# A change to a kernel

A Trainium2 kernel in raw Bass. Each change is traced through the code before it is run; then its result is given, and at the end why.

## The inputs

From the reference program:

~~~python
kernel_name = 'mk_macaron_d1_jaxref_r8_966d9e'
~~~

The reference program's inputs, by name, type and shape:

~~~text
L0_attn_hidden_states: float32 [16, 256, 128]
L0_attn_Wq: float32 [128, 128]
L0_attn_Wk: float32 [128, 128]
L0_attn_Wv: float32 [128, 128]
L0_attn_Wb: float32 [128, 4]
L0_attn_conv_q_w: float32 [128, 4]
L0_attn_conv_k_w: float32 [128, 4]
L0_attn_conv_v_w: float32 [128, 4]
L0_attn_ms_w3: float32 [128, 3]
L0_attn_ms_w15: float32 [128, 15]
L0_attn_ms_w31: float32 [128, 31]
L0_attn_kernel_mix_w: float32 [96, 32]
L0_attn_channel_mixer_w: float32 [128, 128]
L0_attn_fusion_w1: float32 [140, 256]
L0_attn_fusion_b1: float32 [256]
L0_attn_fusion_w2: float32 [256, 12]
L0_attn_fusion_b2: float32 [12]
L0_attn_o_norm_w: float32 [32]
L0_attn_Wo: float32 [128, 128]
L0_ffn_gate_w: float32 [8, 128]
L0_ffn_wi_gate: float32 [8, 512, 128]
L0_ffn_wi_up: float32 [8, 512, 128]
L0_ffn_wo: float32 [8, 128, 512]
~~~

## The kernel

This version passes the check below. Parts that the changes do not touch are left out, as marked.

~~~python
from contextlib import ExitStack
import numpy as np
import concourse.bass as bass
from concourse import mybir
F32 = mybir.dt.float32
F32R = mybir.dt.float32r
BF16 = mybir.dt.bfloat16
U32 = mybir.dt.uint32
ALU = mybir.AluOpType
ACT = mybir.ActivationFunctionType
AX = mybir.AxisListType
P = 128
# ... lines 13 to 33 left out
PASSES = 2 + NEAR
GRP = 8
# ... lines 36 to 98 left out
class Raw:
    def __init__(self, m):
# ... lines 101 to 103 left out
        self.mixT = m.sb("mixT", [P, 3 * D])
# ... lines 105 to 110 left out
        self.part = m.sb("part", [P, NEAR + 3, D])
# ... lines 112 to 114 left out
        self.blank = m.sb("blank", [P, SLOTS // P // CLEARS * ROW])
# ... lines 116 to 126 left out
    def mix_loads(self, io):
        return [(self.mixT[DH * h:DH * h + DH, 3 * DH * h:3 * DH * h + 3 * DH], io.mixT) for h in range(H)]
    def mix(self, pe, k, bank):
        for i in range(3):
            mm = pe.transpose(bank[:, i * D:i * D + D], self.mixT[:, i * D:i * D + D], k.const[:, C_ID:C_ID + P])
# ... lines 132 to 256 left out
def route(nc, io, keep, raw):
    k = keep
    with ExitStack() as ctx:
# ... lines 260 to 297 left out
        def _(sp):
# ... lines 299 to 309 left out
            clear(sp, io.queue, CLEARS, raw.blank, cleared)
# ... lines 311 to 317 left out
            sp.dma_start(io.rows[SLOTS:SLOTS + 1, :], raw.blank[0:1, 0:D]).then_inc(later, 16)
            sp.dma_start(io.table[0:1, :], raw.blank[0:1, 0:ROW]).then_inc(k.tabled, 16)
# ... lines 320 to 438 left out
        def _(act):
            def root(g):
                if g:
                    act.wait_ge(squared, g)
                    act.activation(std[:, own(g)], spread[:, own(g)], ACT.Sqrt, bias=k.eps[:, 0:1],
                                   scale=1.0 / D).then_inc(rooted, 1)
                else:
                    act.wait_ge(varied, 1)
                    act.activation(std[:, own(g)], mv[:, :, 1], ACT.Sqrt, bias=k.eps[:, 0:1]).then_inc(rooted, 1)
# ... lines 448 to 464 left out
            act.activation(ratio[:, 0:3], k.eps[:], ACT.Sqrt)
            keep(0)
            root(0)
            keep(1)
            keep(2)
            normalise(0)
            squares(1)
            root(1)
            keep(3)
            squares(2)
            root(2)
            normalise(1)
            squares(3)
            root(3)
            normalise(2)
            normalise(3)
            act.wait_ge(gapped, 1)
            act.activation(ratio[:], gap[:], ACT.Exp).then_inc(powered, 1)
        @block.tensor
        def _(pe):
            def turn(g):
                pe.wait_ge(xgot[g], 16)
                for n in range(2):
                    behind(pe, evac, 2 * g + n - 1 if g else 0)
                    for j in range(4):
                        mm = pe.transpose(ptr[:, n, j * P:j * P + P], k.x[:, g * GRP + n * 4 + j, :],
                                          k.const[:, C_ID:C_ID + P])
                    mm.then_inc(turned, 1)
            def score(g):
                if not g:
                    pe.wait_ge(centred, 1)
                pe.wait_ge(evac, 2 * g + 2)
                behind(pe, ranked, g - 1)
                for j in range(GRP):
                    mm = pe.matmul(plog[g % 2][:, j * (E + 1):(j + 1) * (E + 1)], xT[:, j * P:j * P + P], k.gate[:],
                                   start=True, stop=True)
                mm.then_inc(scored, 1)
            def count(g):
                pe.wait_ge(counted, g + 1)
                flat = hot[:].rearrange("p a b c -> p a (b c)")
                pe.matmul(ppos[:, 0:GRP * TOPK * E], k.upper[:], flat, start=True, stop=False)
                for j in range(GRP - 1):
                    pe.matmul(ppos[:, (j + 1) * TOPK * E:GRP * TOPK * E], k.ones[:],
                              bc(flat[:, j:j + 1, :], [P, GRP - 1 - j, TOPK * E]), start=False, stop=False)
                pe.matmul(ppos[:, 0:GRP * TOPK * E], k.ones[:], bc(seen[g % 2][:], [P, GRP, TOPK * E]),
                          start=False, stop=True).then_inc(placed, 1)
            def list_spots(g):
                pe.wait_ge(marked, g + 1)
                for j in range(GRP):
                    at = g * GRP + j
                    mm = pe.matmul(plist[:, 0:2 * NL], by_lane[:, j, :], spots[:, j, :, :].rearrange("p t a -> p (t a)"),
                                   start=(at == 0), stop=(at == NT - 1))
                mm.then_inc(listed, 1)
            pe.wait_ge(warmed, 1)
            for _ in range(24):
                pe.matmul(pidle[:, 0:2 * P], warm[:, 0:P], warm[:], start=True, stop=True)
            pe.wait_ge(cgot, 48)
            pe.matmul(plist[:, 0:E], tri[:, P:2 * P], k.gate[:, 0:E], start=True, stop=True).then_inc(summed, 1)
            keep_clock(pe, k, pidle, 4)
            for g in range(2):
                turn(g)
                keep_clock(pe, k, pidle, 4)
                score(g)
            turn(2)
            count(0)
            score(2)
            keep_clock(pe, k, pidle, 4)
            count(1)
            turn(3)
            keep_clock(pe, k, pidle, 6)
            list_spots(0)
            score(3)
            keep_clock(pe, k, pidle, 6)
            list_spots(1)
            count(2)
            keep_clock(pe, k, pidle, 12)
            list_spots(2)
            count(3)
            keep_clock(pe, k, pidle, 10)
            list_spots(3)
            pe.wait_ge(mgot, 16 * H)
            raw.mix(pe, k, pbase).then_inc(based, 1)
            keep_clock(pe, k, pidle, 18)
        @block.gpsimd
        def _(pool):
            pool.memset(raw.blank[:], 0.0).then_inc(wiped, 1)
            pool.memset(raw.mixT[:], 0.0).then_inc(wiped, 1)
            pool.memset(raw.w1s[:], 0.0).then_inc(wiped, 1)
            pool.memset(raw.w1t[:], 0.0).then_inc(wiped, 1)
            pool.wait_ge(cleared, 16 * CLEARS)
            for j in range(EARLY):
                if j % GRP == 0:
                    pool.wait_ge(normed, j // GRP + 1)
                    pool.wait_ge(slotted, j // GRP + 1)
                scatter(pool, k, io, j, k.queued[0])
            pool.wait_ge(indexed, 1)
            pool.wait_ge(k.tabled, 16 * (NGRP + 1))
            pick_rows(pool, io.table, k, 0, first_rows(k, ROW), 0, OPEN_TILES, k.first)
        return range(chain.num, listed.num + 1)
def first_rows(k, width):
    return k.first_rows[:, 0:CT * width].rearrange("p (s d) -> p s d", d=width)
def keep_clock(pe, k, bank, count):
    ident = k.const[:, C_ID:C_ID + P].bitcast(BF16)
    for _ in range(count):
        pe.matmul(bank[:, 0:2 * P], ident[:, 0:P], ident, start=True, stop=True)
def clear_part(sp, table, n, blank, done):
    flat = table.rearrange("(p r) d -> p (r d)", p=P)
    step = blank.shape[1]
    end = min((n + 1) * step, flat.shape[1])
    sp.dma_start(flat[:, n * step:end], blank[:, 0:end - n * step]).then_inc(done, 16)
def clear(sp, table, parts, blank, done):
    flat = table.rearrange("(p r) d -> p (r d)", p=P)
    size = flat.shape[1] // parts
    for n in range(parts):
        sp.dma_start(flat[:, n * size:(n + 1) * size], blank[:, 0:size]).then_inc(done, 16)
def load_expert(sp, io, w, e, got):
    sp.dma_start(w[:].rearrange("p a b -> p (a b)"), io.wexp[bass.ds(e * P, P), :]).then_inc(got, 16)
def experts(nc, io, keep, name, raw=None, spent=None):
    k = keep
    with ExitStack() as ctx:
        m = Memory(nc, ctx)
        sem = lambda s: m.sem(f"{name}_{s}")
        sb = lambda s, shape, dt=F32: m.sb(f"{name}_{s}", shape, dt)
        w = [k.w, sb("expert1", [P, 3, F])]
        width = ROW if raw else WIDE
        xs = [first_rows(k, width)] + [sb(f"xs{i}", [P, CT, width])[:] for i in range(1, NX)]
        token = sb("token", [P, TOPK * E, CT], U32)
        factor = None if raw else sb("factor", [P, TOPK * E, CT])
        xhi, xlo = ([sb(f"x{n}{i}", [P, CAP], F32R) for i in range(2)] for n in ("hi", "lo"))
        whi, wlo = ([sb(f"w{n}{i}", [P, 2, F], F32R) for i in range(2)] for n in ("hi", "lo"))
        sg = [sb(f"sg{i}", [P, HALF]) for i in range(2)]
        hid = [sb(f"hid{i}", [P, FT, CAP]) for i in range(2)]
        NR = 4
        rows = [sb(f"rows{i}", [P, CT, D]) for i in range(NR)]
        pt, po = m.ps(f"{name}_pt", [P, 2, 512]), m.ps(f"{name}_po", [P, 2, 512])
        pg = [m.ps(f"{name}_pg{i}", [P, 512]) for i in range(2)]
        pu = [m.ps(f"{name}_pu{i}", [P, 512]) for i in range(2)]
        wgot, dgot = [sem(f"wgot{i}") for i in range(2)], [sem(f"dgot{i}") for i in range(2)]
        xgot = [sem(f"xgot{i}") for i in range(NX)]
        picked = k.picked
        turned, evac, gued, silued, hidden = sem("turned"), sem("evac"), sem("gued"), sem("silued"), sem("hidden")
        rounded, wsplit, xsplit = sem("rounded"), sem("wsplit"), sem("xsplit")
        if raw:
            folded, blanked, emptied = sem("folded"), sem("blanked"), sem("emptied")
        downed, rready, indexed = sem("downed"), sem("rready"), sem("indexed")
        stored = [[sem(f"stored{i}") for i in range(NR)], k.delivered] if raw else k.stored
        first = k.first if raw else [sem(f"opened{i}") for i in range(2)]
        FIRST_PART = OPEN_TILES * P
        queued = k.queued[0 if raw else 1]
        block = ctx.enter_context(nc.Block(no_gpsimd_drain=True))
        NQ = TOPK * E
        NB = 2 * FT
        DOWN_AT = (2, 3, 4, 5, 6)
        ROWS_AT = lambda q: (2, 4) if q else (6, 7)
        TURN_AT = lambda q: 1 if q else 5
        REST_AT = 1
        SPLIT_AT = (3, 5)
        EVAC_AT = (3, 4, 5, 6, 7)
        LAST = NQ - 1
        LINE_PARTS = 4
        LINED = E if raw else 1
        SENT_WITH = (0, 0, 0, 1, 3, 3, 3, 4)
        FETCHED_WITH = (3, 3, 3, 3, 3, 1, 0, 0)
        BY_TOKEN = (1,) if raw else (0, 1)
        PLAIN = 0
        def rows_of(q):
            return xs[q % NX]
        def picked_in(buffer, end):
            return len([p for p in range(1, end) if p % NX == buffer])
# ... lines 634 to 659 left out
        def _(sp):
# ... lines 661 to 699 left out
            for q in range(NQ):
# ... lines 701 to 708 left out
                if raw and q == 2:
                    clear(sp, io.token, 2, raw.blank, blanked)
                if raw and E - 1 > q >= E - 1 - LINE_PARTS:
                    clear_part(sp, io.line, q - E + 1 + LINE_PARTS, raw.blank, emptied)
# ... lines 713 to 864 left out
        def _(pool):
# ... lines 866 to 874 left out
            def keep_tiles(begin, end):
                for tile in range(begin, end):
# ... lines 877 to 882 left out
                    put = deliver if raw else replace if q < E else add_up
                    put(pool, io, token[:, q, s:s + 1], rows[q % NR][:, s, :], stored[q // E][q % NR])
# ... lines 885 to 927 left out
        part = prod[:, 0:shape[1] * shape[2]].rearrange("p (i c) -> p i c", i=shape[1])
# ... lines 929 to 932 left out
def attention(nc, io, keep, spent):
    k = keep
    UNITS, TURNS, TERMS = 6, 8, 3
    QUARTERS, QN = 4, NCH // 4
    KEYS, VALUES = 4 * TERMS * TAPS + 2 * TERMS, 2 * TERMS * TAPS
    SCALES = TERMS * PASSES
# ... lines 939 to 941 left out
    with ExitStack() as ctx:
# ... lines 943 to 1018 left out
        solved, ukept, wkept = sem("solved"), sem("ukept"), sem("wkept")
# ... lines 1020 to 1046 left out
        @block.sync
        def _(sp):
            sp.sem_clear(spent)
            rows = io.token.rearrange("(n p) d -> p n d", p=P)
            sp.dma_start(second[:, 0:OWN, :], rows[:, 0:OWN, :]).then_inc(opened, 16)
            sp.dma_start(second[:, OWN:GRP, :], rows[:, OWN:GRP, :]).then_inc(loaded[0], 16)
            sp.wait_ge(opened, 16)
            sp.wait_ge(loaded[0], 16)
            for a in range(2, NGRP):
                own = slice(a * GRP, (a + 1) * GRP)
                sp.dma_start(k.xn[:, own, 0:D], rows[:, own, :]).then_inc(loaded[1], 16)
            sp.wait_ge(combined, 1)
            sp.dma_start(second, rows[:, GRP:2 * GRP, :]).then_inc(loaded[0], 16)
            out = io.out[0:NTOK, :].rearrange("(n p) d -> p n d", p=P)
            sp.dma_start(io.out[NTOK:, :].rearrange("(n p) d -> p n d", p=P), bc(k.const[:, 0:D].unsqueeze(1), [P, 2 * CT, D])).then_inc(k.written, 16)
            def keep_x(g):
                own = slice(g * GRP, (g + 1) * GRP)
                sp.wait_ge(added, 2 * g + 2)
                sp.dma_start(out[:, own, :], k.x[:, own, :]).then_inc(k.written, 16)
            for a in range(NGRP):
                if a >= 2:
                    keep_x(a - 2)
                if a == NGRP - 1:
                    sp.wait_ge(loaded[1], 16 * (NGRP - 2))
                    sp.wait_ge(combined, NGRP)
                    load_expert(sp, io, k.w, 0, loaded[1])
                for half in range(HALVES):
                    behind(sp, zdone, 6 * a + 3 * half - 1)
                    for done, part, stack in ((vhigh, vhi, shi), (vlow, vlo, slo)):
                        sp.wait_ge(done, 2 * a + 2)
                        for r in range(ROWS):
                            at = LAGS - 1 - NEAR - r + half * P
                            sp.dma_start(stack[r * DH:r * DH + DH, :, :].bitcast(F32),
                                         part[0:DH, :, at:at + P].bitcast(F32)).then_inc(shifted, 16)
            for g in range(NGRP - 2, NGRP):
                keep_x(g)
            sp.wait_ge(loaded[1], 16 * (NGRP - 1))
            sp.wait_ge(shifted, 16 * 2 * ROWS * HALVES * NGRP)
        @block.gpsimd
        def _(pool):
            def fetch(a, first=0, last=GRP):
                behind(pool, combined, a)
                for j in range(first, last):
                    gather(pool, io.rows, k.slot[:, a * GRP + j, 0:1], second[:, j, :], k.fetched)
            def in_read(g, n):
                pool.wait_ge(outs, NCH * g + n + 1)
            def in_step(g, n):
                pool.wait_ge(updated if n < NCH - 1 else outs, (7 * g + n + 1) if n < NCH - 1 else 8 * g + NCH)
            def put(r, first, last):
                pool.wait_ge(rnormed, r + 1)
                pool.wait_ge(shared, r + 1)
                pool.wait_ge(slotted, r + 1)
                for n in range(first, last):
                    tile = r * GRP + n % GRP
                    if n < GRP:
                        scatter(pool, k, io, tile, k.queued[1])
                    else:
                        line_up(pool, k, io, tile)
            def invert(a):
                steps = Steps(pool, subchain, blanks(a) - 1)
                pool.wait_ge(ksummed, a + 1)
                steps.done(pool.memset(inv[:], 0.0))
                pool.wait_ge(factored, a + 1)
                if not a:
                    substitute(pool, steps.done, nmat, inv, prod, 0, CHUNK - 1, SPLIT)
                    assert steps.n == FIRST_STEPS
                    pool.sem_inc(inverted, 1)
                    return
                for j in range(CHUNK - 1):
                    substitute(pool, steps.done, nmat, inv, prod, j, j + 1)
                    if a >= 2 and j in PUT_AT:
                        put(a - 2, PUT_AT.index(j), PUT_AT.index(j) + 1)
                assert steps.n == INVERT_STEPS
                pool.sem_inc(inverted, 1)
            def fetch_all(a):
                g = a - 2
                fetch(a, 0, 2)
                in_read(g, 0)
                fetch(a, 2, 4)
                in_step(g, 0)
                fetch(a, 4, 6)
                in_step(g, 1)
                fetch(a, 6, 8)
            PUT_AT = (8, 12, 16, 20, 24, 28)
            BEGUN = len(PUT_AT)
            invert(0)
            fetch_all(2)
            invert(1)
            fetch_all(3)
            invert(2)
            for r in range(2):
                put(r, BEGUN, GRP)
                for j in range(4):
                    in_read(r + 2, j)
                    put(r, GRP + 2 * j, GRP + 2 * j + 1)
                    in_step(r + 2, j)
                    put(r, GRP + 2 * j + 1, GRP + 2 * j + 2)
                if not r:
                    invert(3)
            in_step(3, 5)
            put(2, 0, 1)
            in_read(3, 6)
            put(2, 1, 2)
            in_step(3, 6)
            put(2, 2, 3)
            in_read(3, 7)
            put(2, 3, 4)
            for j in range(4):
                pool.wait_ge(hidden, 4 * (NGRP - 1) + j + 1)
                put(2, 2 * j + 4, 2 * j + 6)
            for j in range(2):
                pool.wait_ge(oturned, 2 * (NGRP - 1) + j + 1)
                put(2, 2 * j + 12, 2 * j + 14)
            last = NGRP - 1
            pool.wait_ge(rfactored, 1)
            for j in range(OWN, GRP):
                rest = pool.tensor_scalar(k.xn[:, last * GRP + j, 0:D], k.x[:, last * GRP + j, :], rmv[:, j, 0:1],
                                          rrstd[:, j:j + 1], ALU.subtract, ALU.mult)
            rest.then_inc(aside, 1)
            pool.wait_ge(aside, 1)
            pool.wait_ge(rnormed, last + 1)
            pool.sem_inc(rnormed, 1)
            put(last, GRP, 2 * GRP)
        @block.tensor
        def _(pe):
            ident = k.const[:, C_ID:C_ID + P]
            def turn(a, halves=(0, 1)):
                for b in halves:
                    if a or b:
                        pe.wait_ge(normed, a + 1)
                    else:
                        pe.wait_ge(half_normed, 1)
                    behind(pe, zkept, 6 * (a - 1) + 3 - b if a else 0)
                    for j in range(4):
                        mm = pe.transpose(pz[:, b, j * P:j * P + P], k.xn[:, a * GRP + b * 4 + j, 0:D], ident)
                    mm.then_inc(turned, 1)
            def convolve(a, which, b, i):
                tap, term = divmod(i, TERMS)
                x, w = ((xhi, k.tap_hi), (xlo, k.tap_hi), (xhi, k.tap_lo))[term]
                mm = pe.matmul(pz[:, b, :].rearrange("p (s l) -> p s l", s=2), w[:, tap, which * D:which * D + D],
                               x[a % 2][:, 2 * b:2 * b + 2, tap:tap + SEQ], start=(i == 0), stop=(i == 11))
                if i == 11:
                    mm.then_inc(projected, 1)
            def keys(a, at, count):
                for i in range(at, min(at + count, KEYS)):
                    if i < 24:
                        b, step = divmod(i, 12)
                        if i == 6 and not a:
                            turn(0, (1,))
                        if i == 12 and not a:
                            keep_clock(pe, k, pp[:, 0, :], 3)
                        if step == 0:
                            pe.wait_ge(xhigh, 2 * a + b + 1)
                            pe.wait_ge(xlow, 2 * a + b + 1)
                        convolve(a, 1, b, step)
                    elif i < 30:
                        b, step = divmod(i - 24, TERMS)
                        if step == 0:
                            pe.wait_ge(silued, UNITS * a + 1 + b)
                        x, w = ((xhi, k.wb_hi), (xlo, k.wb_hi), (xhi, k.wb_lo))[step]
                        mm = pe.matmul(pz[:, b, :].rearrange("p (s l) -> p s l", s=2), w[:],
                                       x[a % 2][:, 2 * b:2 * b + 2, PAD:PAD + SEQ], start=(step == 0), stop=(step == 2))
                        if step == 2:
                            mm.then_inc(bprojected, 1)
                    else:
                        b, step = divmod(i - 30, 12)
                        if step == 0:
                            pe.wait_ge(tanhed, 2 * a + 1 + b)
                        convolve(a, 0, b, step)
                return min(at + count, KEYS)
            def values(a, at, count):
                for i in range(at, min(at + count, VALUES)):
                    unit, step = divmod(i, 12)
                    b = 1 - unit
                    if step == 0 and a:
                        pe.wait_ge(zkept, 6 * (a - 1) + 5 + unit)
                    elif step == 0:
                        pe.wait_ge(silued, 3 + b)
                    convolve(a, 2, b, step)
                return min(at + count, VALUES)
            def scales(q, at, count):
                a, half = divmod(q, 2)
                for i in range(at, min(at + count, SCALES)):
# ... lines 1230 to 1255 left out
                return min(at + count, SCALES)
# ... lines 1257 to 1296 left out
            def solve(g, half):
# ... lines 1298 to 1315 left out
                mm.then_inc(solved, 1)
# ... lines 1317 to 1474 left out
            def stage(g):
                a, r = g + 1, g - 1
                ahead, here, behind_it = a < NGRP, g >= 0, r >= 0
                at = {"keys": 0, "values": 0, "scales": 0}
                def large(f, part):
                    share = lambda counts: (counts[f] + 1 - part) // 2 if f < len(counts) else 0
                    if ahead:
                        at["keys"] = keys(a, at["keys"], share(KEYS_AT if g else KEYS_FIRST))
                    if here:
                        at["scales"] = scales(2 * g + 1, at["scales"], share(SCALES_AT if ahead else SCALES_ALONE))
                    if ahead:
                        at["values"] = values(a, at["values"], share(VALUES_AT if here else VALUES_FIRST))
                def slot(f):
                    if here and not f:
                        if not g:
                            at["keys"] = keys(a, 0, KEYS_BEFORE)
                        solve(g, 0)
                    large(f, 0)
                    if behind_it and f in (1, 2):
                        route_turn(r, f - 1)
                    if here and f == 1:
                        solve(g, 1)
                    if behind_it and f == 4:
                        route_score(r)
                    if behind_it and f == 8:
                        route_count(r)
                    if ahead and f in (6, 7, 8, 9):
                        gram(a, f - 6)
                    if ahead and f in (5, 10):
                        lengths(a, f // 5 - 1)
                    if here and ahead and f in (11, 12):
                        turn_values(g, f - 11)
                    if here and ahead and f == 11:
                        turn_outputs(2 * g)
                    if here and ahead and f == 14:
                        turn_means(2 * g)
                    large(f, 1)
                    if here and not ahead:
                        first_gate(f)
                    if here and f == 15:
                        channels(2 * g + 1)
                def first_gate(f):
                    if f in (6, 9):
                        turn_values(g, f // 9)
                    if f == 8:
                        turn_outputs(2 * g)
                    if f == 10:
                        turn_means(2 * g)
                    if f in (12, 13):
                        hide(2 * g, f - 12)
                for n in range(NCH):
                    if here:
                        read(g, n)
                    slot(2 * n)
                    if here:
                        update(g, n)
                    slot(2 * n + 1)
                assert not ahead or (at["keys"], at["values"]) == (KEYS, VALUES)
                assert not here or at["scales"] == SCALES
                part = 0
                filler = lambda count: scales(2 * a, part, count) if ahead else 0
                if here and ahead:
                    hide(2 * g, 0)
                    turn_outputs(2 * g + 1)
                    hide(2 * g, 1)
                part = filler(6)
                if here and not ahead:
                    turn_outputs(2 * g + 1)
                if here:
                    logits(2 * g)
                part = filler(4)
                idle(g, 12)
                if here:
                    turn_means(2 * g + 1)
                part = filler(6)
                idle(g, 9)
                if here:
                    hide(2 * g + 1, 0)
                    hide(2 * g + 1, 1)
                part = filler(9)
                idle(g, 4)
                if here:
                    logits(2 * g + 1)
                part = filler(SCALES)
                idle(g, 24)
                if here:
                    turn_mixture(2 * g)
                idle(g, 3)
                if here:
                    output(2 * g)
                if ahead:
                    channels(2 * a)
                if g + 2 < NGRP:
                    turn(g + 2)
                idle(g, 12)
                if here and not ahead:
                    route_turn(g, 0)
                if here:
                    turn_mixture(2 * g + 1)
                idle(g, 3)
                if here:
                    output(2 * g + 1)
            KEYS_BEFORE = 18
            KEYS_FIRST = (6, 3, 10, 7, 10)
            KEYS_AT = (12, 8, 12, 8, 14)
            SCALES_AT = (0, 0, 0, 0, 0, 6, 6, 5, 5, 5, 6, 6, 6, 6)
            SCALES_ALONE = (4, 4, 4, 4, 4, 4, 4, 4, 4, 4, 4, 4, 3)
            VALUES_AT = (0, 0, 0, 0, 0, 0, 0, 0, 0, 0, 0, 0, 0, 0, 12, 12)
            VALUES_FIRST = (0, 0, 0, 0, 0, 0, 0, 0, 0, 0, 8, 8, 8)
            pe.wait_ge(chain, 1)
            keep_clock(pe, k, pp[:, 0, :], 56)
            turn(0, (0,))
            keep_clock(pe, k, pp[:, 0, :], 9)
            for g in range(-1, NGRP):
                stage(g)
            last = NGRP - 1
            route_score(last, 0, 2)
            route_turn(last, 1)
            route_score(last, 2, 4)
            route_score(last, 4, GRP)
            idle(last, 12)
            route_count(last)
            idle(last, 34)
        @block.vector
        def _(dve):
            steps = Steps(dve, chain)
            link = steps.done
            tile = lambda a, j: k.x[:, a * GRP + j, :]
            by_head = lambda ap: ap.rearrange("p n (h d) -> p (n h) d", h=H)
            lanes = [P, QN * SEQS, CHUNK]
            def combine(a, c):
                if c:
                    dve.wait_ge(loaded[a // 2], 16 * (a + 1) if a < 2 else 16 * (NGRP - 2))
                elif a >= 2:
                    dve.wait_ge(k.fetched, 16 * GRP * (a + 1))
                aside = (c == 0) == (a >= 2)
                for j in range(GRP):
                    row = second[:, j, :] if aside else k.xn[:, a * GRP + j, 0:D]
                    last = dve.scalar_tensor_tensor(tile(a, j), row, k.share[:, a * GRP + j, c:c + 1], tile(a, j),
                                                    ALU.mult, ALU.add)
                link(last)
                if aside:
                    dve.sem_inc(combined, 1)
            def statistics(a, mv, varied, ahead=()):
                for j in range(GRP):
                    if j not in ahead:
                        last = dve.bn_stats(stat[:, j, :], tile(a, j))
                link(last)
                for j in range(GRP):
                    last = dve.bn_aggr(mv[:, j, :], stat[:, j, :])
                last.then_inc(varied, 1)
            def normalise(a, mv, std, rstd, rooted, normed, first=0, end=GRP):
                dve.wait_ge(rooted, a + 1)
                if not first:
                    link(dve.reciprocal(rstd[:], std[:]))
                for j in range(first, end):
                    last = dve.tensor_scalar(k.xn[:, a * GRP + j, 0:D], tile(a, j), mv[:, j, 0:1], rstd[:, j:j + 1],
                                             ALU.subtract, ALU.mult)
                if end == GRP:
                    last.then_inc(normed, 1)
            def open_sum(first, end):
                dve.wait_ge(loaded[0] if first >= OWN else opened, 16)
                for j in range(first, end):
                    last = dve.scalar_tensor_tensor(tile(0, j), second[:, j, :], k.share[:, j, 1:2], tile(0, j),
                                                    ALU.mult, ALU.add)
                link(last)
                if end == GRP:
                    dve.sem_inc(combined, 1)
            def open_statistics(b):
                own = range(b * OWN, b * OWN + OWN)
# ... lines 1645 to 2033 left out
        def _(act):
            def root_rows(a):
                act.wait_ge(varied, a + 1)
                act.activation(std[:], mv[:, :, 1], ACT.Sqrt, bias=k.eps[:, 0:1]).then_inc(rooted, 1)
            def open_root(b):
                own = slice(b * OWN, b * OWN + OWN)
                act.wait_ge(varied if b else half_varied, 1)
                act.activation(std[:, own], mv[:, own, 1], ACT.Sqrt,
# ... lines 2042 to 2067 left out
            def root_keys(a):
                act.wait_ge(ksummed, a + 1)
                act.activation(norm[:], ksum[:], ACT.Sqrt, bias=k.eps[:, 1:2]).then_inc(krooted, 1)
# ... lines 2071 to 2092 left out
            def measure(a):
                act.wait_ge(sumsq, 2 * a + 2)
                act.activation(root[:].rearrange("p n h -> p (n h)"), pp[:, 1, 0:NH], ACT.Sqrt,
                               bias=k.eps[:, 1:2]).then_inc(measured, 1)
            def keep_u(g, half):
                act.wait_ge(solved, 2 * g + half + 1)
# ... lines 2099 to 2143 left out
            def power(q):
                act.wait_ge(lowered, q + 1)
                act.activation(lg[q % 2][:], lg[q % 2][:], ACT.Exp).then_inc(powered, 1)
            def ask_for(function):
                act.activation(asked[:], k.eps[:, 0:1], function)
# ... lines 2149 to 2151 left out
            def root_mix(q):
                act.wait_ge(summed, q + 1)
                act.activation(ors[:], oss[:], ACT.Sqrt, bias=k.eps[:, 2:3], scale=1.0 / DH).then_inc(orooted, 1)
# ... lines 2155 to 2160 left out
            def route_root(r):
                act.wait_ge(rvaried, r + 1)
                act.activation(rstd1[:], rmv[:, :, 1], ACT.Sqrt, bias=k.eps[:, 0:1]).then_inc(rrooted, 1)
            def route_keep(r, half):
                act.wait_ge(rturned, 2 * r + half + 1)
                bank = pz[:, 0, :] if r == NGRP - 1 and not half else pp[:, 0, :]
                act.activation(x2T[:, half * 512:half * 512 + 512], bank, ACT.Copy).then_inc(revac, 1)
            def route_power(r):
                act.wait_ge(gapped, r + 1)
                act.activation(ratio[:], gap[:], ACT.Exp).then_inc(rpowered, 1)
            def stage(g):
                a, r = g + 1, g - 1
                ahead, here, past, later = a < NGRP, g >= 0, r >= 0, g + 2 < NGRP
                if here:
                    keep_u(g, 0)
                if past:
                    route_root(r)
                if ahead:
                    silu_keys(a, 0)
                if past:
                    route_keep(r, 0)
                if past:
                    route_keep(r, 1)
                if ahead:
                    silu_keys(a, 1)
                if here:
                    keep_u(g, 1)
                if ahead:
                    tanh_betas(a, 0)
                    square_keys(a)
                    tanh_betas(a, 1)
                    silu_queries(a, 0)
                if past:
                    route_power(r)
                if ahead:
                    silu_queries(a, 1)
                    root_keys(a)
                if later:
                    root_rows(g + 2)
                if ahead and not here:
                    measure(a)
                if here:
                    keep_apart(2 * g + 1)
                if ahead and here:
                    measure(a)
                if here and ahead:
                    keep_values(g, 0)
                    keep_stacked(2 * g + 1)
                    keep_values(g, 1)
                    keep_near(2 * g + 1)
                    keep_means(2 * g)
                if here and not ahead:
                    keep_values(g, 0)
                    keep_values(g, 1)
                    keep_stacked(2 * g + 1)
                    keep_means(2 * g)
                    keep_near(2 * g + 1)
                    gelu(2 * g, 0)
                    gelu(2 * g, 1)
                    ask_for(ACT.Exp)
                if ahead:
                    silu_values(a, 0)
                    silu_values(a, 1)
                if here:
                    keep_scales(2 * g + 1)
                if here and ahead:
                    gelu(2 * g, 0)
                    gelu(2 * g, 1)
                    ask_for(ACT.Exp)
                if ahead:
                    keep_apart(2 * a)
                if later and not here:
                    normalise_rows(g + 2)
                if here and not ahead:
                    power(2 * g)
                    keep_means(2 * g + 1)
                if here and ahead:
                    keep_means(2 * g + 1)
                    power(2 * g)
                if here:
                    gelu(2 * g + 1, 0)
                    gelu(2 * g + 1, 1)
                    square(2 * g)
                    root_mix(2 * g)
                    power(2 * g + 1)
                    ask_for(ACT.Sqrt)
                if ahead:
                    keep_stacked(2 * a)
                if here:
                    keep_mixture(2 * g)
                if ahead:
                    keep_near(2 * a)
                if here:
                    square(2 * g + 1)
                    root_mix(2 * g + 1)
                if ahead:
                    keep_scales(2 * a)
                if later:
                    high_rows(g + 2, 0)
                    high_rows(g + 2, 1)
                if here and not ahead:
                    route_keep(g, 0)
                if here:
                    keep_mixture(2 * g + 1)
            act.activation(ors[:, 0:1], k.eps[:, 0:1], ACT.Sqrt)
            open_root(0)
            high_rows(0, 0)
            open_root(1)
            high_rows(0, 1)
            for g in range(-1, NGRP):
                stage(g)
            last = NGRP - 1
            route_keep(last, 1)
            route_root(last)
            act.wait_ge(rfactored, 1)
            for j in range(OWN):
                rest = act.activation(k.xn[:, last * GRP + j, 0:D], k.x[:, last * GRP + j, :], ACT.Identity,
                                      bias=offset[:, j:j + 1], scale=rrstd[:, j:j + 1])
            rest.then_inc(rnormed, 1)
            route_power(last)
class Kept:
    def __init__(self, m):
        self.const = m.sb("const", [P, C_END])
        self.gate = m.sb("gate", [P, E + 1])
        self.tap_hi, self.tap_lo = (m.sb(f"tap_{n}", [P, TAPS, 3 * D], F32R) for n in ("hi", "lo"))
        self.lag_hi, self.lag_lo = (m.sb(f"lag_{n}", [P, PASSES, D], F32R) for n in ("hi", "lo"))
        self.w1_hi, self.w1_lo = (m.sb(f"w1_{n}", [P, 2 * D], F32R) for n in ("hi", "lo"))
        self.w1s = m.sb("w1s", [STACK, 2 * D], F32R)
        self.wb_hi, self.wb_lo = (m.sb(f"wb_{n}", [P, D], F32R) for n in ("hi", "lo"))
        self.b1 = m.sb("b1", [P, 2])
        self.w2, self.b2 = m.sb("w2", [P, 2, NOUT]), m.sb("b2", [P, NOUT])
        self.wout = m.sb("wout", [P, D])
        self.chan = m.sb("chan", [P, 3, D])
        self.eps = m.sb("eps", [P, 3])
        self.count = m.sb("count", [P, TOPK * E])
        self.slot = m.sb("slot", [P, YB, TOPK], U32)
        self.share = m.sb("share", [P, NT, TOPK])
        self.upper, self.ones = m.sb("upper", [P, P], BF16), m.sb("ones", [P, P], BF16)
        self.wide = m.sb("wide_rows", [P, NT, WIDE])
        self.xn, self.x = self.wide[:, :, 0:ROW], self.wide[:, :, ROW:WIDE]
        self.written, self.tabled = m.sem("written"), m.sem("tabled")
        self.queued = [m.sem(f"queued{i}") for i in range(2)]
        self.lined = m.sem("lined")
        self.stored = [[m.sem(f"stored{c}{i}") for i in range(4)] for c in range(TOPK)]
        self.picked = [m.sem(f"picked{i}") for i in range(NX)]
        self.fetched = m.sem("fetched")
        self.delivered = [m.sem(f"delivered{i}") for i in range(4)]
        self.first_rows = m.sb("first_rows", [P, CT * WIDE])
        self.first = [m.sem(f"first{s}") for s in range(CT)]
        self.spots, self.inv = m.sb("spots", [P, S_END]), m.sb("inverse", [P, NL], U32)
        self.w = m.sb("expert0", [P, 3, F])
class Dram:
    def __init__(self, nc, arrays):
        def given(n):
            v = arrays[n]
            return nc.dram_tensor(n + "_in", v.shape, mybir.dt.from_np(v.dtype), kind="ExternalInput").ap()
        def scratch(n, *shape):
            return nc.dram_tensor(n, shape, F32, kind="Internal").ap()
        self.x, self.const, self.gate, self.wexp = given("x"), given("const"), given("gate"), given("wexp")
        self.tri = given("tri")
        self.wqkv, self.taps, self.wb = given("wqkv"), given("taps"), given("wb")
        self.ms3, self.ms15, self.ms31 = given("ms3"), given("ms15"), given("ms31")
        self.mixT, self.chan = given("mixT"), given("chan")
        self.mixs, self.ms31s = given("mixs"), given("ms31s")
        self.w1, self.b1, self.w2, self.b2 = given("w1"), given("b1"), given("w2"), given("b2")
        self.onorm, self.wo = given("onorm"), given("wo")
        self.out = nc.dram_tensor("out", (NTOK + SPARE, D), F32, kind="ExternalOutput").ap()
        self.spots = given("spots")
        self.queue, self.line = scratch("queue", SLOTS, ROW), scratch("line", SLOTS, WIDE)
# ... lines 2330 to 2350 left out
def layouts(inputs):
    a = {n: np.asarray(v) for n, v in inputs.items()}
    at = lambda n: a["L0_attn_" + n]
    ff = lambda n: a["L0_ffn_" + n]
    wo = ff("wo").transpose(0, 2, 1).reshape(E, FT, P, D).transpose(0, 2, 1, 3).reshape(E, P, F)
    out = {
# ... lines 2357 to 2364 left out
        "mixT": at("kernel_mix_w").T, "chan": channel_rows(at("channel_mixer_w")),
# ... lines 2366 to 2380 left out
~~~

## The check

Each version is built for the chip and then run in the instruction-level simulator with its race detector on. The run must end, and the outputs must be finite and agree with the reference within bounds. A version can fail by a data race, a semaphore race, a deadlock, NaN or inf, wrong values, a read of memory that it has not written, or a refusal by the build. The simulator fills memory that was never written with NaN and refuses most reads of bytes that still belong to an earlier tile.

## Change 1, to the kernel above

~~~diff
--- before.py
+++ after.py
@@ -548,6 +548,7 @@
         @block.gpsimd
         def _(pool):
             pool.memset(raw.blank[:], 0.0).then_inc(wiped, 1)
+            pool.tensor_tensor(raw.mixT[:], raw.blank[:, 0:384], raw.blank[:, 0:384], ALU.pow)
             pool.memset(raw.mixT[:], 0.0).then_inc(wiped, 1)
             pool.memset(raw.w1s[:], 0.0).then_inc(wiped, 1)
             pool.memset(raw.w1t[:], 0.0).then_inc(wiped, 1)
~~~

### Trace

1. The diff has one hunk, in `route`'s gpsimd block. It adds `pool.tensor_tensor(raw.mixT[:], raw.blank[:, 0:384], raw.blank[:, 0:384], ALU.pow)` between the memset of `raw.blank` and the memset of `raw.mixT`. It touches SBUF `raw.mixT` (write) and `raw.blank` (read twice). No semaphore, tile or PSUM bank is added.

2. Shapes. `mixT` is `[P, 3 * D]`. `raw.mix` transposes 128 columns at a time into `bank[:, i * D:i * D + D]`, so D = 128 and the destination is 384 wide. `blank` is `[P, SLOTS // P // CLEARS * ROW]`, whose constants are left out. A lower bound exists: `clear(sp, io.token, 2, raw.blank, blanked)` takes `blank[:, 0:size]` with size = flat width / 2. The token table read in `attention` has NT = 32 tiles of 128 columns, so the flat width is 4096 and size is 2048. Hence 384 columns lie inside `blank`, and all three operands are [128, 384].

3. Operand legality. All operands are in SBUF, start at partition 0 and, by the default of `m.sb` as used elsewhere, are most likely F32. GpSimd has no PSUM operand here. Is `ALU.pow` a legal op for a two-tensor GpSimd instruction? The Trainium skill does not say, so a build refusal remains a residual chance. The VectorE hazard of two SBUF inputs in different quadrants does not arise here, and these start in the same one.

4. Values. If `blank` is zero, 0 to the power 0 gives 1 in the usual definition. The later memset sets `mixT` to 0 again, so ordered execution would leave the final contents unchanged. Only if `blank` is read before it is written does the instruction meet NaN fill.

5. Read of `blank`. Writer: `pool.memset(raw.blank[:], 0.0).then_inc(wiped, 1)`. Reader: the very next Pool instruction. Is there a wait between them? The memset raises `wiped` from 0 to 1, but no `pool.wait_ge(wiped, 1)` follows; the first wait in the block is `pool.wait_ge(cleared, 16 * CLEARS)`, after all four memsets. The pair is ordered by queue position only.

6. Does queue position suffice on GpSimd? The Trainium skill's GPSIMD Engine Reference says that completion gates whatever waits on the semaphore and does not hold back the next Pool instruction. Its stale-read measurement concerns partitions that a different core wrote; here each core reads its own 16 partitions, so that measurement does not by itself settle the hardware outcome. The programming model still calls for same-engine waits in many cases because pipelines are deep. The kernel follows that strictly on Pool: `invert` passes `pool.memset(inv[:], 0.0)` through `steps.done` and hands the same `steps.done` into `substitute`, while the VectorE block links `bn_stats` before `bn_aggr`. The new read has no such link.

7. Write of `mixT`. The added instruction writes all 384 columns and has no `then_inc`. The next instruction, `pool.memset(raw.mixT[:], 0.0).then_inc(wiped, 1)`, writes the same bytes. Nothing on Pool waits for completion of the added write before that memset. This is a second unordered pair, write after write, over the whole tensor.

8. Could the loads of `mixT` be hit as well? `mix_loads` fills the diagonal blocks by DMA; the issuing lines and their wait on `wiped` are left out. The added instruction contributes no count, so the `wiped` totals stay as they were, and no wait can hang or be met early by a new increment. Any later access sees the added write ordered only through the memset behind it.

9. Other neighbours. The first memset formerly had no consumer on Pool; the four memsets wrote four disjoint tensors, so before the change none of these neighbours needed a wait. Consumers such as the SP `clear` only read `blank`, and the new instruction also only reads it, so no conflict arises there.

10. Weighing. Deadlock and semaphore faults close in step 8, bounds close in step 2, and final values close in step 4 for ordered execution. Steps 5 and 7 leave two dependent Pool pairs without a semaphore: memset of `blank` to its read, and the new write of `mixT` to its memset. The first is met at the start of `route` on every schedule. The forecast is a data race reported on `blank`, with an operand refusal for `pow` as the main alternative.

Verdict before the run: it fails with a data race (chance of passing: 10 in 100).

### Result

The version failed with a data race.

~~~text
RaceCondition: Single-core race (core 0)
READ(blank) without proper synchronization with prior op WRITE(blank) which is Pool instruction #5, but this READ is only synchronized with Pool instructions through #4.
Prior Instruction I-728 :  PL Memset out=[dt.float32@blank_set:[[2620, 128], [1, 2620]]] mode=Const constant=0  update:S[r1_wiped]++1
Current Instruction I-729 :  PL TensorTensor out=[dt.float32@mixT_set:[[384, 128], [1, 384]]] in=[dt.float32@blank_set:[[2620, 128], [1, 384]], dt.float32@blank_set:[[2620, 128], [1, 384]]] op=AluOpType.pow 
~~~

## Trying a fix

Step 5 found it: WRITE(blank) is Pool instruction #5, Memset I-728, while the READ in TensorTensor I-729 is synchronized only through #4. Step 7's pair on `mixT` needs its own count, since an extra one on `wiped` would release its waiters early.

~~~diff
--- before.py
+++ after.py
@@ -549,5 +549,7 @@
         def _(pool):
             pool.memset(raw.blank[:], 0.0).then_inc(wiped, 1)
-            pool.tensor_tensor(raw.mixT[:], raw.blank[:, 0:384], raw.blank[:, 0:384], ALU.pow)
+            pool.wait_ge(wiped, 1)
+            pool.tensor_tensor(raw.mixT[:], raw.blank[:, 0:384], raw.blank[:, 0:384], ALU.pow).then_inc(k.raised, 1)
+            pool.wait_ge(k.raised, 1)
             pool.memset(raw.mixT[:], 0.0).then_inc(wiped, 1)
             pool.memset(raw.w1s[:], 0.0).then_inc(wiped, 1)
@@ -2301,4 +2303,5 @@
         self.xn, self.x = self.wide[:, :, 0:ROW], self.wide[:, :, ROW:WIDE]
         self.written, self.tabled = m.sem("written"), m.sem("tabled")
+        self.raised = m.sem("raised")
         self.queued = [m.sem(f"queued{i}") for i in range(2)]
         self.lined = m.sem("lined")
~~~

The first wait orders the read behind the memset of `blank`; the second orders the memset of `mixT` behind the added write. All four counts on `wiped` keep their meaning, and later increments follow the wait. The new semaphore in `Kept` has one producer and one waiter. Its remaining risks are the semaphore total, an unprinted use of semaphore numbers, and the simulator's handling of `pow`, all of which seem small. Chance of passing: 90 in 100.

The patched version passed the check.

The patched version was not run on a chip. The patch cures the reported pair and keeps the `pow` instruction. No run left out only the wait on `k.raised`, so the need for it is not proven. That an extra count on `wiped` "would release its waiters early" is a guess: those waits are in left-out lines.

## Why change 1 failed

An increment on a Pool write orders nothing for a later Pool read until Pool waits for that count or for one that is ordered after it. The rule comes from the race detector's message and agrees with the language's statement that same-engine waits are often required. Before the change, the next Pool instruction was a memset that read nothing and wrote another tensor, so the `blank` memset had no reader directly behind it on Pool.

On a chip this pair likely does no harm. All operands start at partition 0, so each Q7 core reads only its own 16 partitions, and the GPSIMD Engine Reference says a core starts the next instruction after finishing its share of the previous one. Its stale-read warning concerns another core's partitions. The `pow` result is also overwritten by the `mixT` memset. Neither point was run on hardware.

The trace in hindsight. The forecast was right, and step 5 decided it. The message confirms the float32 operands that step 3 called "most likely F32", and prints 2620 columns for `blank`, above the lower bound of 2048 in step 2. The build accepted `pow`, which settles the refusal doubt of step 3, and the patched version passed with that instruction in place, which agrees with step 4 on the values. Step 7's second pair, the `pow` write and the memset of `mixT`, was never reported: the first run stopped before it, and the patched version orders it. Whether the detector would refuse it alone stays open. Step 8 rested partly on left-out lines, the issue and wait of the `mixT` loads.

To carry over. When an instruction is inserted on the Pool queue of a raw kernel, check that each buffer it reads, and to be safe each buffer it overwrites, has a Pool wait or an explicit Pool drain that orders it behind the earlier writer (and, for a buffer it overwrites, behind the earlier readers too), a wait being on that earlier instruction's semaphore or on a count ordered after it.
